# A change to a kernel

A Trainium2 kernel in raw Bass. Each change is traced through the code before it is run; then its result is given, and at the end why.

## The inputs

From the reference program:

~~~python
kernel_name = 'mk_gnn_preln_d4_gnn_r8_9b9afd'
~~~

The reference program's inputs, by name, type and shape:

~~~text
x: float32 [1250, 512]
src: int32 [20000]
dst: int32 [20000]
L0_gnn_W_l: float32 [512, 512]
L0_gnn_b_l: float32 [512]
L0_gnn_W_r: float32 [512, 512]
L0_gnn_gamma: float32 [512]
L0_gnn_beta: float32 [512]
L1_gnn_norm1_g: float32 [512]
L1_gnn_norm1_b: float32 [512]
L1_gnn_norm2_g: float32 [512]
L1_gnn_norm2_b: float32 [512]
L1_gnn_W_conv: float32 [512, 512]
L1_gnn_b_conv: float32 [512]
L1_gnn_Wq: float32 [512, 512]
L1_gnn_Wk: float32 [512, 512]
L1_gnn_Wv: float32 [512, 512]
L1_gnn_Wo: float32 [512, 512]
L1_gnn_proj: float32 [256, 64]
L2_gnn_Ws: float32 [8, 512, 64]
L2_gnn_Wb: float32 [8, 64]
L2_gnn_a_w: float32 [8, 128]
L2_gnn_a_b: float32 [8]
L3_gnn_W: float32 [512, 1536]
~~~

## The kernel

This version passes the check below. Parts that the changes do not touch are left out, as marked.

~~~python
from contextlib import ExitStack
import concourse.bass as bass
from concourse import mybir
ALU = mybir.AluOpType
ACT = mybir.ActivationFunctionType
AX = mybir.AxisListType.X
F32, BF16, F16 = mybir.dt.float32, mybir.dt.bfloat16, mybir.dt.float16
I32, I16 = mybir.dt.int32, mybir.dt.int16
RMAX = bass.bass_isa.ReduceOp.max
N, E, D = 1250, 20000, 512
TILES, ROWS = 10, 125
KD = D // 128
CHUNK = 125
CHUNKS = 4
GROUPS = E // (CHUNKS * CHUNK)
H, DH = 8, 64
VA = DH + 1
NPERF, MPERF = 256, 256
PB = NPERF // 128
# ... lines 20 to 25 left out
HEAD_HALF = 5
LEAD = 16
# ... lines 28 to 34 left out
QUAD = 4
BARRED = 2.0 ** 100
HINT = 2.0 ** -25
FLOOR = -18.0
# ... lines 39 to 44 left out
def block_at(ps, rows, t):
    at = 512 * (t // 4) + ROWS * (t % 4)
# ... lines 47 to 51 left out
def gnn_program(nc, a, out, layers=4):
    ctx = ExitStack()
    with ctx:
# ... lines 55 to 62 left out
        cntT = sb("cntT", [128, TILES, N], I16)
# ... lines 64 to 76 left out
        hint_c = sb("hint_c", [128, 1])
        barred_c = sb("barred_c", [128, 1])
# ... lines 79 to 92 left out
        scl1 = sb("scl1", [128, KD])
        shf1 = sb("shf1", [128, KD])
# ... lines 95 to 114 left out
        fold = sb("fold", [128, DH])
# ... lines 116 to 121 left out
        AW = 31808
        arena = sb("arena", [128, AW])
        def region(off, shape, dt=F32):
            n = 1
            for s in shape:
                n *= s
            words = (n * SIZE[dt] + 3) // 4
            assert off + words <= AW, (off, words)
            v = arena[:, off:off + words]
            if dt != F32:
                v = v.bitcast(dt)
            if len(shape) == 2:
                v = v.rearrange("p (a b) -> p a b", a=shape[0])
            if len(shape) == 3:
                v = v.rearrange("p (a b c) -> p a b c", a=shape[0], b=shape[1])
            if len(shape) == 4:
                v = v.rearrange("p (a b c d) -> p a b c d", a=shape[0], b=shape[1], c=shape[2])
            return v
        h_nm = region(0, [TILES, D])
        hT = region(6250, [KD, N])
        rdeg_b = region(11250, [N])
        pos_b = region(12500, [N])
        h_pair = [region(2560 * i, [TILES, D], F16) for i in range(2)]
        G = 13750
# ... lines 146 to 149 left out
        iota_h = region(G + 3900, [N], F16)
# ... lines 151 to 161 left out
        aggT = region(G, [KD, N])
        yT = region(G + 5000, [KD, N])
# ... lines 164 to 166 left out
        cntT_16 = [region(G + 14750 + 625 * i, [N], F16) for i in range(2)]
        oT = region(G + 16800, [KD, NPERF])
# ... lines 169 to 172 left out
        attnT = region(G + 1024, [KD, NPERF])
        sq = region(G + 4096, [2, KD * NPERF])
        kf = region(G + 4096, [H, PB * MPERF])
        qkT = region(G + 8192, [2, KD * NPERF])
        qfT = region(G + 10300, [H, PB * NPERF])
        v_perf = region(G + 16800, [PB, H, VA])
# ... lines 179 to 197 stand in the diff
        hT3 = region(5120, [KD, N])
        w_k, w_q, w_v = [region(10120 + 2048 * i, [KD, D]) for i in range(3)]
# ... lines 200 to 209 stand in the diff
        psS = [small[:, 0:512], small[:, 512:1024]]
        def shift_ps(h):
            return psW[1][0:3 * TILES, 1024:1024 + ROWS] if h == 0 else small[0:3 * TILES, 384:384 + ROWS]
        turned_a = psW[1][0:ROWS, 0:1024].rearrange("p (b c) -> p b c", b=2)[:, :, 0:4 * ROWS].rearrange("p b (c i) -> p b c i", i=ROWS)
# ... lines 214 to 219 left out
        def acc_view(ps):
            return ps[0:ROWS, 0:1024].rearrange("p (u c) -> p u c", u=2)[:, :, 0:HEAD_HALF * VA].rearrange(
                "p u (t d) -> p u t d", d=VA)
        names = """ident_set w_gat_in sel_set x_in edges_in vec_in w_in wv_in wo_in edges_f32 edges_turned
# ... lines 224 to 226 left out
            x_plus_h h1_made h_split cT_wide cT_used lo_wide lo_made lo_used agg_full agg_read w_turned
# ... lines 228 to 230 left out
            atT_out o_full o_out conv_full conv_out wx_full wx_out wa_made c_full
            c_out rows_full rows_out rows_kept cols_turned cols_out gat_w_in ln_made none_made hi_made lo_made2 bb0_in bb1_in
            tb0_in tb1_in max2_made shift_made shift_turned shift_row shift_kept shift_lo_in shift_hi_in masked2
            relu2_made z2_made exp2_made used2 acc2_full acc2_out turned2 ones_set acc_read proj3_full proj3_1 proj3_out v3_full v3_hi v3_out
            stack0_set stack1_set w_maxed w_spread fit_set log_set score3_full score3_read max3_made exp3_made turned3a turned3b
            hi3a hi3b lo3a lo3b pv3_full o3_out folded3 waits_taken var_ready root_out dve_done stored phase_done pool_done""".split()
        S = {n: sem(n) for n in names}
# ... lines 238 to 248 left out
        def after(eng, signal, count):
            if not isinstance(count, int) or count > 0:
                eng.wait_ge(S[signal], count)
        def split_cols(eng, done, dst, rest, src):
            part = [dst[:, i, :] if len(dst.shape) == 3 else dst[:, :, i, :] for i in range(3)]
            done(eng.tensor_copy(part[0], src))
            done(eng.tensor_tensor(rest, src, part[0], ALU.subtract))
            done(eng.tensor_copy(part[1], rest))
            return eng.tensor_tensor(part[2], rest, part[1], ALU.subtract)
# ... lines 258 to 260 left out
        def _(sp):
# ... lines 262 to 273 left out
            for r in range(2):
                sp.dma_start(proj_nat[:, :, DH * r:DH * r + DH],
# ... lines 276 to 279 left out
            sp.dma_start(w_b, a["L1_gnn_Wk"].rearrange(rows, p=128)).then_inc(S["w_in"], 16)
            sp.dma_start(wv, a["L1_gnn_Wv"].rearrange(rows, p=128)).then_inc(S["wv_in"], 16)
            sp.dma_start(wo, a["L1_gnn_Wo"].rearrange(rows, p=128)).then_inc(S["wo_in"], 16)
            phase_end(sp, 3)
# ... lines 284 to 290 stand in the diff
            phase_end(sp, 4)
            def sources_in(h):
                sp.dma_start(b_bc[h % 2], rows_kept[H + h, :].partition_broadcast(128)).then_inc(S[f"bb{h % 2}_in"], 16)
            def targets_in(h):
                sp.dma_start(t_bc[h % 2], rows_kept[h, :].partition_broadcast(128)).then_inc(S[f"tb{h % 2}_in"], 16)
            def shift_in(h, signal, lo, hi):
                parts3 = shift_kept[h, :].rearrange("(r i) -> r i", r=3)
                sp.dma_start(ln_hi[ROWS:128, lo:hi, :], parts3.unsqueeze(1).to_broadcast([3, hi - lo, N])).then_inc(S[signal], 16)
# ... lines 299 to 309 stand in the diff
                sp.wait_ge(S["shift_kept"], 16 * (h + 1))
                if h >= 1:
                    sp.wait_ge(S["masked2"], TILES * (h - 1) + HEAD_HALF)
                shift_in(h, "shift_lo_in", 0, HEAD_HALF)
                if 1 <= h < H - 1:
                    sp.wait_ge(S["relu2_made"], TILES * h)
                    targets_in(h + 1)
                if h + 2 < H:
                    sp.wait_ge(S["max2_made"], TILES * (h + 1))
                    sources_in(h + 2)
                if h >= 1:
                    sp.wait_ge(S["masked2"], TILES * h)
                shift_in(h, "shift_hi_in", HEAD_HALF, TILES)
# ... lines 323 to 327 left out
            def stack(h):
                g, b, own = h // 2, h % 2, slice(DH * (h % 2), DH * (h % 2) + DH)
                for dst, src in ((q_both[b][0:DH, :], q_hi), (q_both[b][DH:128, :], q_lo), (k_both[b][0:DH, :], k_hi),
                                 (k_both[b][DH:128, :], k_hi), (k_rest[b][0:DH, :], k_lo)):
                    sp.dma_start(dst, src[own, g, :]).then_inc(S[f"stack{b}_set"], 16)
# ... lines 333 to 342 left out
            for n, part in ((18, slice(0, D - DH)), (20, slice(D - DH, D))):
                sp.wait_ge(S["acc_read"], H + n)
                sp.dma_start(rows_out[:, :, part], x_nm[0:ROWS, :, part]).then_inc(S["stored"], 16)
# ... lines 346 to 348 left out
        def _(pool):
# ... lines 350 to 354 left out
            pool.memset(bar_c[:, :], BARRED).then_inc(S["bars_set"], 1)
# ... lines 356 to 381 left out
            for t in range(TILES):
                pool.wait_ge(S["h_made"], t + 1)
                pool.tensor_tensor(x_nm[0:ROWS, t, :], x_nm[0:ROWS, t, :], h32[t % RING][0:ROWS, :], ALU.add).then_inc(S["x_plus_h"], 1)
# ... lines 385 to 390 left out
            pool.memset(v_gat[0:ROWS, :, :, DH], 1.0).then_inc(S["ones_set"], 1)
# ... lines 392 to 407 left out
        def _(act):
            def copy(dst, src, **k):
                return act.activation(dst, src, ACT.Copy, **k)
            for n in range(2 * KD):
                act.wait_ge(S["w_turned"], n + 1)
                w = (w_a, w_b)[n // KD]
                copy(w[:, n % KD, :], psW[n % 2][:, 512 * (n // 2 % 3):512 * (n // 2 % 3) + 512]).then_inc(S["w_turn_read"], 1)
            def turned_counts(t, r):
# ... lines 416 to 419 left out
                copy(cntT[0:ROWS, lo:hi, t * ROWS:(t + 1) * ROWS], src).then_inc(S["counts_turn_read"], 1)
            for t in range(TILES):
# ... lines 422 to 426 left out
                copy(cnt_f[t % 3][0:ROWS, :], psW[t % 2][0:ROWS, 0:N], accum_out=deg_col[0:ROWS, t:t + 1]).then_inc(S["counts_f32"], 1)
                if t == 0:
                    act.wait_ge(S["bars_set"], 1)
                act.activation(mask[0:ROWS, t, :], psW[t % 2][0:ROWS, 0:N], ACT.Relu, bias=bar_c[0:ROWS, :], scale=-BARRED).then_inc(S["mask_made"], 1)
# ... lines 431 to 436 left out
            copy(row_sb[:, :], psS[1][0:3 * TILES, 0:ROWS]).then_inc(S["deg_row_out"], 1)
# ... lines 438 to 442 left out
            def scale_y(func):
                for half in range(2):
                    nodes = slice(half * HEAD_HALF * ROWS, (half + 1) * HEAD_HALF * ROWS)
                    for f in range(KD):
                        act.activation(yT[:, f, nodes], yT[:, f, nodes], func, bias=shf[:, f:f + 1],
                                       scale=scl[:, f:f + 1]).then_inc(S["y_scaled"], 1)
# ... lines 449 to 451 left out
            def relu_norm(l):
                take_root(ROWS, TILES)
                act.wait_ge(S["ln_ready"], l + 1)
                for t in range(TILES):
# ... lines 456 to 461 left out
                    act.activation(dst, x_nm[0:ROWS, t, :], ACT.Relu, bias=nbias[0:ROWS, t:t + 1],
                                   scale=rstd[0:ROWS, t:t + 1]).then_inc(S["h_made"], 1)
# ... lines 464 to 467 left out
            def widen(l, big):
                for half in range(2):
                    for j in range(TILES):
# ... lines 471 to 473 left out
                        elif n >= TILES:
                            act.wait_ge(S["agg_full"], 2 * l + half)
                        copy(cntT_16[j % 2][0:ROWS, :], cntT[0:ROWS, j, :]).then_inc(S["cT_wide"], 1)
                    with act.If(big > 0):
                        for j in range(TILES):
                            n = TILES * (2 * l + half) + j
                            if j >= 2:
                                act.wait_ge(S["lo_used"], n - 1)
# ... lines 482 to 487 stand in the diff
            widen(0, big)
            act.wait_ge(S["vec_in"], 16 * 10)
            act.wait_ge(S["x_plus_h"], TILES)
            for f in range(KD):
                act.wait_ge(S["y_full"], f + 1)
                act.activation(yT[:, f, :], psW[f % 2][:, 0:N], ACT.Identity, bias=bl_c[:, f:f + 1]).then_inc(S["y_out"], 1)
# ... lines 494 to 497 left out
            if layers >= 2:
                relu_norm(1)
                take_root(128, KD)
                for r in range(2):
                    act.wait_ge(S["qk_full"], r + 1)
                    act.mul(qkT[:, r, :], psW[r][:, 0:KD * NPERF], DH ** -0.25).then_inc(S["qk_out"], 1)
                act.wait_ge(S["proj_turned"], 1)
                copy(projT[:, :], psW[1][:, 1024:1024 + MPERF]).then_inc(S["proj_out"], 1)
                act.wait_ge(S["kbias_set"], 1)
                for h in range(H):
                    for b in range(PB):
                        e = act.activation(kf[:, h, MPERF * b:MPERF * b + MPERF], head_bank(h)[:, MPERF * b:MPERF * b + MPERF],
                                           ACT.Exp, bias=kbias[:, h, b:b + 1])
                    e.then_inc(S["kf_exp"], 1)
                for h in range(H):
                    act.wait_ge(S["uq_max"], h + 1)
                    for b in range(PB):
                        e = act.activation(qf[:, h, MPERF * b:MPERF * b + MPERF], head_bank(h)[:, MPERF * b:MPERF * b + MPERF],
                                           ACT.Exp, bias=qbias[:, h, b:b + 1])
                    e.then_inc(S["qf_exp"], 1)
                for h in range(H):
                    act.wait_ge(S["qf_turned"], h + 1)
                    copy(qfT[:, h, :], psS[h % 2][:, :]).then_inc(S["qfT_out"], 1)
                act.wait_ge(S["at_turned"], 1)
                copy(attnT.rearrange("p k n -> p (k n)"), psW[0][:, 0:KD * NPERF]).then_inc(S["atT_out"], 1)
                act.wait_ge(S["o_full"], 1)
# ... lines 524 to 547 stand in the diff
                    copy(w_row[:, :], shift_ps(h)).then_inc(S["shift_row"], 1)
                def positive_part(n):
                    h, t = divmod(n, TILES)
                    act.wait_ge(S[f"tb{h % 2}_in"], 16 * (h // 2 + 1))
                    after(act, "used2", n - RINGS + 1)
                    act.activation(ring[n % RINGS][0:ROWS, :], t_bc[h % 2][0:ROWS, :], ACT.Relu, scale=0.8,
                                   bias=b08[0:ROWS, h, t:t + 1]).then_inc(S["relu2_made"], 1)
                def acc_out(h):
                    after(act, "turned2", h)
# ... lines 557 to 571 stand in the diff
                positive_part(0)
                positive_part(1)
                for n in range(H * TILES):
                    h, t = divmod(n, TILES)
# ... lines 576 to 579 left out
                    act.activation(row, row, ACT.Exp, bias=b02[0:ROWS, h, t:t + 1]).then_inc(S["exp2_made"], 1)
# ... lines 581 to 586 left out
            if layers >= 4:
                relu_norm(3)
                for t in range(TILES):
# ... lines 590 to 592 left out
                    act.activation(v_pair[0:ROWS, t, :, 0, :], psS[t % 2][0:ROWS, :].rearrange("p (h d) -> p h d", h=H), ACT.Copy,
                                   scale=fit[0:ROWS, 0:1]).then_inc(S["v3_hi"], 1)
                for n in range(2 * KD):
                    act.wait_ge(S["proj3_full"], n + 1)
                    act.activation((k_hi, q_hi)[n // KD][:, n % KD, :], psW[n % 2][:, 0:N], ACT.Copy,
                                   scale=fit[:, 1 + n // KD:2 + n // KD]).then_inc(S["proj3_1"], 1)
                def upper(n):
                    pair, s = n // 2, n % 2
                    dst = turned[pair % 2][0:ROWS, :, s, :]
                    act.wait_ge(S["turned3a"], n + 1)
                    if s == 0:
                        after(act, "pv3_full", pair - 1)
                    act.mul(dst[:, 0:8, :].rearrange("p (b c) i -> p b c i", b=2), turned_a, UP).then_inc(S["hi3a"], 1)
                    act.wait_ge(S["turned3b"], n + 1)
                    act.mul(dst[:, 8:10, :], turned_b, UP).then_inc(S["hi3b"], 1)
                for n in range(H * TILES + 5):
                    if n >= 6 and n % 2 == 0:
# ... lines 610 to 616 stand in the diff
                        act.wait_ge(S["max3_made"], n + 1)
                        row = row3[n % ROWS3][0:ROWS, :]
                        act.activation(row, row, ACT.Exp, bias=neg_max[0:ROWS, n % TILES:n % TILES + 1], scale=unit[0:ROWS, 0:1],
                                       accum_out=den3[0:ROWS, n:n + 1]).then_inc(S["exp3_made"], 1)
            phase_end(act, 6)
        @block.vector
        def _(dve):
            done = Order(dve, S["dve_done"])
            tt, ts, stt = dve.tensor_tensor, dve.tensor_scalar, dve.scalar_tensor_tensor
# ... lines 626 to 647 left out
            done(ts(tile_hi, tile_lo, float(ROWS), None, ALU.add))
            done(tt(flag[0], largest, tile_lo.unsqueeze(2).to_broadcast(shape), ALU.is_ge))
            done(tt(flag[1], smallest, tile_hi.unsqueeze(2).to_broadcast(shape), ALU.is_lt))
            done(tt(flag[0], flag[0], flag[1], ALU.mult))
            done(tt(flag[1], flag[0], up, ALU.mult))
            done(dve.tensor_reduce(hi, flag[1], AX, ALU.max))
            done(tt(flag[1], flag[0], down, ALU.mult))
# ... lines 655 to 688 left out
            def rsqrt(dst, var):
                rows, cols = dst.shape
                ts(var_eps[0:rows, 0:cols], var, EPS, None, ALU.add).then_inc(S["var_ready"], 1)
# ... lines 692 to 694 left out
            def ln_stats(l):
# ... lines 696 to 702 left out
                stt(nbias[0:ROWS, :], mv[0:ROWS, :, 0], -1.0, rstd[0:ROWS, :], ALU.mult, ALU.mult).then_inc(S["ln_ready"], 1)
                for t in range(TILES):
                    dve.wait_ge(S["h_turned"], TILES * l + t + 1)
                    dve.tensor_copy((hT if l < 3 else hT3)[:, :, t * ROWS:(t + 1) * ROWS], psS[t % 2][:, 0:KD * ROWS].rearrange("p (k c) -> p k c", k=KD)).then_inc(S["hT_made"], 1)
                    if l < 2:
                        dve.wait_ge(S["h1_made"], TILES * l + t + 1)
                        stt(h_pair[1][0:ROWS, t, :], h32[t % RING][0:ROWS, :], HS, h_pair[0][0:ROWS, t, :], ALU.mult, ALU.subtract).then_inc(S["h_split"], 1)
            def low_counts(l, half, big):
                with dve.If(big > 0):
                    for j in range(TILES):
                        dve.wait_ge(S["lo_wide"], TILES * (2 * l + half) + j + 1)
                        tt(cntT_16[j % 2][0:ROWS, :], cntT[0:ROWS, j, :], cntT_16[j % 2][0:ROWS, :], ALU.subtract).then_inc(S["lo_made"], 1)
            def bn_over_nodes(src, ready, gamma, beta, s_out, b_out):
# ... lines 716 to 720 left out
                for f in range(KD):
                    s = dve.bn_aggr(bnv[:, f, :], bns[:, f, :, :].rearrange("p c s -> p (c s)"))
                done(s)
                rsqrt(s_out[:, :], bnv[:, :, 1])
# ... lines 725 to 730 stand in the diff
                    tt(x_nm[0:ROWS, t, :], x_nm[0:ROWS, t, :], psS[t % 2][0:ROWS, :], ALU.add).then_inc(S["x_updated"], 1)
                    if t >= 1:
                        dve.wait_ge(S["x_updated"], base + t)
                        x_stats(t - 1)
                dve.wait_ge(S["x_updated"], base + TILES)
            def sums(h, signal, steps):
                dve.wait_ge(S[signal], steps)
                acc = acc_view(small)
                rd = rden[0:ROWS, :]
                rd2 = rd.rearrange("p (u t) -> p u t", u=2)
                done(ts(rd2, acc[:, :, :, DH], TINY, None, ALU.max))
                done(dve.reciprocal(rd, rd))
                done(tt(head_sum[0:ROWS, :, :, :], acc[:, :, :, 0:DH], rd2.unsqueeze(3).to_broadcast([ROWS, 2, HEAD_HALF, DH]), ALU.mult))
                xs = x_nm[0:ROWS, :, :].rearrange("p t (h d) -> p t h d", h=H)[:, :, h, :]
                tt(xs, xs, head_sum[0:ROWS, :, :, :].rearrange("p u t d -> p (u t) d"), ALU.add).then_inc(S["acc_read"], 1)
# ... lines 746 to 748 left out
            done(blocks_out(dve.tensor_copy, pos_b, psW[0], 128))
            done(dve.tensor_reduce(bnd[:, 0, 0:1], pos_b[0:1, :], AX, ALU.max))
            done(ts(bnd[:, 0, 0:1], bnd[:, 0, 0:1], EXACT16, None, ALU.is_gt))
            done(dve.tensor_copy(bounds_i[:, 3 * TILES:3 * TILES + 1], bnd[:, 0, 0:1]))
            phase_end(dve, 1)
            big = has_big_count(dve)
            ln_stats(0)
            done(ts(rdeg_b, pos_b, 1.0, None, ALU.max))
            done(dve.reciprocal(rdeg_b, rdeg_b))
            done(ts(rdeg_b, rdeg_b, 1.0 / HS, None, ALU.mult))
            done(ts(pos_b, pos_b, 1.0, None, ALU.min))
            for k in range(KD):
                if k % 2 == 0:
                    low_counts(0, k // 2, big)
                    dve.wait_ge(S["agg_full"], k // 2 + 1)
                tt(aggT[:, k, :], psW[k % 2][:, 0:N], rdeg_b, ALU.mult).then_inc(S["agg_read"], 1)
            dve.wait_ge(S["vec_in"], 16 * 10)
            bn_over_nodes(yT, lambda f: dve.wait_ge(S["y_out"], f + 1), ga0_c, be0_c, scl, shf).then_inc(S["y_stats"], 1)
# ... lines 767 to 769 left out
            if layers >= 2:
                ln_stats(1)
                bn_over_nodes(hT, lambda f: dve.wait_ge(S["hT_made"], TILES * 2), g1_c, b1_c, scl1, shf1).then_inc(S["bn1_ready"], 1)
                done(dve.memset(v_perf[:, :, :, DH:VA], 1.0))
                dve.wait_ge(S["v_full"], 1)
                for b in range(PB):
                    c = dve.tensor_copy(v_perf[:, b, :, 0:DH], psS[b][:, :].rearrange("p (h d) -> p h d", h=H))
                c.then_inc(S["v_out"], 1)
                dve.wait_ge(S["qk_out"], 2)
                tt(sq, qkT, qkT, ALU.mult).then_inc(S["sq_made"], 1)
# ... lines 780 to 789 left out
                stt(kbias[:, :, :], kdiag[:, :, :], -1.0, kmaxa[:, :].unsqueeze(2).to_broadcast([128, H, PB]),
                    ALU.mult, ALU.subtract).then_inc(S["kbias_set"], 1)
                for h in range(H):
                    dve.wait_ge(S["kf_exp"], h + 1)
                    ts(kf[:, h, :], kf[:, h, :], MPERF ** -0.5, KEPS, ALU.mult, ALU.add).then_inc(S["kf_made"], 1)
                for h in range(H):
                    dve.wait_ge(S["uq_full"], h + 1)
                    done(dve.tensor_reduce(qmax[:, h, :], head_bank(h).rearrange("p (b m) -> p b m", b=PB), AX, ALU.max))
                    stt(qbias[:, h, :], qdiag[:, h, :], -1.0, qmax[:, h, :], ALU.mult, ALU.subtract).then_inc(S["uq_max"], 1)
                for h in range(H):
                    dve.wait_ge(S["qf_exp"], h + 1)
                    ts(qf[:, h, :], qf[:, h, :], MPERF ** -0.5, KEPS, ALU.mult, ALU.add).then_inc(S["qf_made"], 1)
                for h in range(H):
                    dve.wait_ge(S["kv_full"], h + 1)
                    dve.tensor_copy(kv_perf[:, h, :, :], psW[h % 2][:, 0:PB * VA].rearrange("p (b d) -> p b d", b=PB)).then_inc(S["kv_out"], 1)
                for h in range(H):
                    dve.wait_ge(S["at_full"], h + 1)
                    at = psW[h % 2][:, 512:512 + PB * VA].rearrange("p (b d) -> p b d", b=PB)
                    done(ts(pz[:, h, :], at[:, :, DH], KEPS, None, ALU.add))
                    done(dve.reciprocal(pz[:, h, :], pz[:, h, :]))
# ... lines 810 to 824 stand in the diff
                        done(tt(prod, w_gat[:, k, :, :], half, ALU.mult))
# ... lines 826 to 856 stand in the diff
                       ALU.add).then_inc(S["wx_out"], 1)
                def largest_source(q):
                    h, i = divmod(q, TILES)
                    if i == 0:
                        dve.wait_ge(S[f"bb{h % 2}_in"], 16 * (h // 2 + 1))
                        after(dve, "shift_made", h - 1)
                    after(dve, "max2_made", q)
                    take_wait()
# ... lines 865 to 886 stand in the diff
                    dve.wait_ge(S["relu2_made"], n + 1)
                    tt(row, psW[0][0:ROWS, 0:N], row, ALU.add).then_inc(S["z2_made"], 1)
                    if n + LEAD < H * TILES:
                        largest_source(n + LEAD)
                    if n % TILES == 4 and n >= TILES:
                        sums(n // TILES - 1, "turned2", n // TILES)
                    if n >= H * TILES - TILES:
                        t = n - (H - 1) * TILES
                        if t == 0:
                            dve.wait_ge(S["max2_made"], H * TILES)
                        tt(log_tile(t)[0:ROWS, :], ln_hi[0:ROWS, t, :], ln_lo[0:ROWS, t, :], ALU.subtract).then_inc(S["log_set"], 1)
                sums(H - 1, "turned2", H)
                SUM_STEPS = 3
            phase_end(dve, 5)
            if layers >= 4:
                ln_stats(3)
# ... lines 903 to 907 left out
                done(ts(w_all[:, :], w_all[:, :], float(D), LEAST, ALU.mult, ALU.max))
                done(dve.reciprocal(fit[:, :], w_all[:, :]))
                ts(fit[:, :], fit[:, :], TOP16, None, ALU.mult).then_inc(S["fit_set"], 1)
                dve.wait_ge(S["fit_set"], 1)
                done(tt(unit[:, 3:4], fit[:, 1:2], fit[:, 2:3], ALU.mult))
                done(ts(unit[:, 1:2], unit[:, 3:4], DH ** 0.5, None, ALU.mult))
                done(dve.reciprocal(unit[:, 0:1], unit[:, 1:2]))
                done(ts(unit[:, 2:3], unit[:, 0:1], -1.0, None, ALU.mult))
                done(ts(unit[:, 3:4], fit[:, 0:1], UP, None, ALU.mult))
                def scaled_logs(t):
                    dve.wait_ge(S["log_set"], t + 1)
                    return ts(log_tile(t)[0:ROWS, :], log_tile(t)[0:ROWS, :], unit[0:ROWS, 1:2], LOWEST, ALU.mult, ALU.max)
                for t in range(TILES):
                    dve.wait_ge(S["v3_hi"], t + 1)
                    stt(v_pair[0:ROWS, t, :, 1, :], psS[t % 2][0:ROWS, :].rearrange("p (h d) -> p h d", h=H), fit[0:ROWS, 0:1],
                        v_pair[0:ROWS, t, :, 0, :], ALU.mult, ALU.subtract).then_inc(S["v3_out"], 1)
                    scaled_logs(t).then_inc(S["log_set"], 1)
                for n in range(2 * KD):
                    hi, lo = ((k_hi, k_lo), (q_hi, q_lo))[n // KD]
                    dve.wait_ge(S["proj3_1"], n + 1)
                    stt(lo[:, n % KD, :], psW[n % 2][:, 0:N], fit[:, 1 + n // KD:2 + n // KD], hi[:, n % KD, :],
                        ALU.mult, ALU.subtract).then_inc(S["proj3_out"], 1)
                def lower(n):
                    dst = turned[n // 2 % 2][0:ROWS, :, :, :]
# ... lines 932 to 934 left out
                    stt(wide(2 + s), turned_a, UP, wide(s), ALU.mult, ALU.subtract).then_inc(S["lo3a"], 1)
                    dve.wait_ge(S["hi3b"], n + 1)
                    stt(dst[:, 8:10, 2 + s, :], turned_b, UP, dst[:, 8:10, s, :], ALU.mult, ALU.subtract).then_inc(S["lo3b"], 1)
                def add_quad(q):
# ... lines 939 to 942 left out
                    for i in range(QUAD):
                        h, t = divmod(QUAD * q + i, TILES)
                        own = x_nm[0:ROWS, t, DH * h:DH * h + DH]
                        at = 512 + DH * (QUAD * (q % 2) + i)
                        m = stt(own, small[0:ROWS, at:at + DH], den3[0:ROWS, QUAD * q + i:QUAD * q + i + 1], own, ALU.mult, ALU.add)
                    m.then_inc(S["acc_read"], 1)
                dve.wait_ge(S["log_set"], 2 * TILES)
                for n in range(H * TILES + 2):
                    if n < H * TILES:
# ... lines 952 to 955 left out
                        dve.tensor_tensor_reduce(row3[n % ROWS3][0:ROWS, :], psW[0][0:ROWS, 0:N], log_tile(t)[0:ROWS, :], 1.0, LOWEST,
                                                 ALU.add, ALU.max, mcol[0:ROWS, t:t + 1]).then_inc(S["score3_read"], 1)
                        dve.wait_ge(S["score3_read"], n + 1)
                        ts(neg_max[0:ROWS, t:t + 1], mcol[0:ROWS, t:t + 1], unit[0:ROWS, 2:3], CAP, ALU.mult, ALU.min).then_inc(S["max3_made"], 1)
# ... lines 960 to 966 left out
        def _(pe):
# ... lines 968 to 973 left out
            for s in range(2):
                for g in range(CHUNKS):
                    at = (CHUNKS * s + g) * GROUPS
# ... lines 977 to 983 left out
            for n in range(2 * KD):
# ... lines 985 to 987 left out
                for o in range(KD):
                    at = 512 * (n // 2 % 3) + 128 * o
# ... lines 990 to 1051 left out
            def aggregate(l, big):
                def tile(half, j, start):
                    for kk in range(2):
                        k = 2 * half + kk
                        if start and half == 1:
                            pe.wait_ge(S["agg_read"], l * KD + kk + 1)
# ... lines 1058 to 1062 left out
                for half in range(2):
# ... lines 1064 to 1073 left out
                    m.then_inc(S["agg_full"], 1)
            def turn_back(base):
                for t in range(TILES):
                    if t % HEAD_HALF == 0:
                        pe.wait_ge(S["y_scaled"], KD * (2 * (base // TILES) + t // HEAD_HALF + 1))
# ... lines 1079 to 1083 left out
            big = has_big_count(pe)
            turn_h(0)
            aggregate(0, big)
            for f in range(KD):
                pe.wait_ge(*((S["y_out"], f - 1) if f >= 2 else (S["agg_read"], KD - 1 + f)))
                for k in range(2 * KD):
                    w, r = ((w_b, hT), (w_a, aggT))[k // KD]
                    if f == 0 and k == KD:
                        pe.wait_ge(S["agg_read"], KD)
# ... lines 1093 to 1096 left out
            if layers >= 2:
# ... lines 1098 to 1116 left out
                for r in range(2):
                    for hh in range(H // 2):
                        for b in range(PB):
                            at = 2 * ((r * H // 2 + hh) * PB + b)
# ... lines 1121 to 1124 left out
                def features(r, h):
                    p = slice(DH * (h % 2), DH * (h % 2) + DH)
                    for b in range(PB):
                        at = NPERF * (h // 2) + 128 * b
# ... lines 1129 to 1168 left out
                for k in range(KD):
                    for b in range(PB):
                        m = turn(psW[0][:, NPERF * k + 128 * b:NPERF * k + 128 * b + 128], attn[:, b, 128 * k:128 * k + 128], 128)
# ... lines 1172 to 1174 left out
                for f in range(KD):
                    for k in range(KD):
                        m = pe.matmul(psW[1][:, NPERF * f:NPERF * f + NPERF], wo[:, k, 128 * f:128 * f + 128], attnT[:, k, :],
# ... lines 1178 to 1180 left out
                aggregate(1, big)
                pe.wait_ge(S["w_in"], 16 * 5)
                for f in range(KD):
                    if f >= 2:
                        pe.wait_ge(S["conv_out"], f - 1)
                    if f == 0:
                        pe.wait_ge(S["agg_read"], 2 * KD - 1)
                    for k in range(KD):
                        if f == 0 and k == KD - 1:
                            pe.wait_ge(S["agg_read"], 2 * KD)
                        m = wide_matmul(pe, psW[f % 2], 128, w_a[:, k, 128 * f:128 * f + 128], aggT[:, k, :], k == 0, k == KD - 1)
# ... lines 1192 to 1196 left out
            if layers >= 3:
# ... lines 1198 to 1201 left out
                for k in range(KD):
                    m = wide_matmul(pe, psW[0], 2 * H, wa[:, k, :], hT[:, k, :], k == 0, k == KD - 1)
                m.then_inc(S["rows_full"], 1)
                for t in range(TILES):
                    if t >= 2:
                        pe.wait_ge(S["wx_out"], t - 1)
                    for k in range(KD):
# ... lines 1209 to 1215 stand in the diff
                        m.then_inc(S["cols_turned"], 1)
                def shift_turn(h):
                    pe.wait_ge(S["shift_made"], h + 1)
                    pe.matmul(shift_ps(h), parts[0:ROWS, :, :].rearrange("p r t -> p (r t)"), ident_bf[0:ROWS, 0:ROWS],
                              start=True, stop=True).then_inc(S["shift_turned"], 1)
                def barred(n):
                    h, t = divmod(n, TILES)
                    if t % HEAD_HALF == 0:
                        pe.wait_ge(S["shift_hi_in" if t else "shift_lo_in"], 16 * (h + 1))
                    if n == 0:
                        pe.wait_ge(S["lo_made2"], TILES)
                    after(pe, "z2_made", n)
                    for lo, hi in PIECES:
                        pe.matmul(psW[0][0:ROWS, lo:hi], sel_w[:, 0:ROWS], ln_hi[:, t, lo:hi], start=True, stop=False)
                    for lo, hi in PIECES:
                        m = pe.matmul(psW[0][0:ROWS, lo:hi], ident_neg[0:ROWS, 0:ROWS], ln_lo[0:ROWS, t, lo:hi], start=False, stop=True)
                    m.then_inc(S["masked2"], 1)
                def weigh2(n):
                    h, t = divmod(n, TILES)
                    pe.wait_ge(S["exp2_made"], n + 1)
                    for c, (lo, hi) in enumerate(PIECES):
                        if t == 0 and h >= 1:
                            pe.wait_ge(S["acc2_out"], 3 * (h - 1) + c + 1)
                        m = pe.matmul(psW[1][0:VA, lo:hi], v_gat[0:ROWS, t, h, :], ring[n % RINGS][0:ROWS, lo:hi],
# ... lines 1240 to 1243 left out
                def turn_out(h):
                    pe.wait_ge(S["acc2_out"], 3 * (h + 1))
                    after(pe, "acc_read", h)
                    for t in range(TILES):
                        m = turn(acc_view(small)[:, t // HEAD_HALF, t % HEAD_HALF, :], o_rows[0:VA, t * ROWS:(t + 1) * ROWS], VA)
                    m.then_inc(S["turned2"], 1)
                pe.wait_ge(S["wx_out"], TILES)
# ... lines 1251 to 1270 left out
            if layers >= 4:
# ... lines 1272 to 1287 left out
                def score(n):
# ... lines 1289 to 1291 left out
                    after(pe, "score3_read", n)
                    own = slice(t * ROWS, (t + 1) * ROWS)
                    b = h % 2
                    wide_matmul(pe, psW[0], ROWS, q_both[b][:, own], k_both[b], True, False)
                    wide_matmul(pe, psW[0], ROWS, q_both[b][0:DH, own], k_rest[b][0:DH, :], False, True).then_inc(S["score3_full"], 1)
                def turn_tile(n):
                    row = row3[n % ROWS3]
                    pe.wait_ge(S["exp3_made"], n + 1)
                    after(pe, "lo3a", n)
# ... lines 1301 to 1303 left out
                    after(pe, "lo3b", n)
# ... lines 1305 to 1307 left out
                def weigh_pair(pair, blocks):
                    h = 2 * pair // TILES
                    if blocks[0] == 0:
# ... lines 1311 to 1318 stand in the diff
                    pe.wait_ge(S["o3_out"], pair + 1)
                    q = pair // 2
# ... lines 1321 to 1329 stand in the diff
                pe.wait_ge(S["acc_read"], H)
                score(0)
                for n in range(H * TILES + 5):
                    if 2 <= n < H * TILES + 2:
# ... lines 1334 to 1361 left out
~~~

## The check

Each version is built for the chip and then run in the instruction-level simulator with its race detector on. The run must end, and the outputs must be finite and agree with the reference within bounds. A version can fail by a data race, a semaphore race, a deadlock, NaN or inf, wrong values, a read of memory that it has not written, or a refusal by the build. The simulator fills memory that was never written with NaN and refuses most reads of bytes that still belong to an earlier tile. The race detector takes semaphore waits and drains, with what follows from them, as order. Queue order serves between TensorE's matmuls and transposes, except in the row-tile case below; on another engine it does not order a compute instruction's write after an earlier compute instruction's read, whatever the distance. It also counts as data races, when nothing orders them, two engines on one PSUM bank and 32-partition quadrant, reads included; two matmuls from different row tiles of one tiling mode into one bank and quadrant; and two Pool instructions in which different Q7 cores both read or both write the same 16 partitions, the cores being counted from each operand's start partition. A wait on an engine's compute instruction covers its earlier compute instructions. Most reads of SBUF or PSUM bytes last written under another tensor's name are refused, padding included.

## Change 1, to the kernel above

~~~diff
--- before.py
+++ after.py
@@ -179,19 +179,19 @@
         kv_perf = region(G + 8192, [H, PB, VA])
         h_gat = region(G + 6250, [TILES, D])
         ln_hi = region(0, [TILES, N], BF16)
-        ln_lo = region(G, [TILES, N], F16)
+        ln_lo = cntT[:, :, :].bitcast(F16)
         ln_row = [region(o, [N]) for o in (11250, 5000)]
         none_row = [region(12500 + 625 * i, [N], BF16) for i in range(2)]
-        v_gat = region(G + 6250, [TILES, H, VA])
+        v_gat = region(G + 5000, [TILES, H, VA])
         w_gat = region(G + 12700, [KD, H, DH])
-        a_rows = region(G + 14750, [H, 2 * DH])
-        wb_row = region(G + 15774, [H, DH])
-        prod = region(G + 16286, [H, DH])
+        a_rows = region(G + 8750, [H, 2 * DH])
+        wb_row = region(G + 16000, [H, DH])
+        prod = region(G + 7500, [H, DH])
         ab_row = region(G + 18050, [H])
         tb_rows = region(G + 16800, [N])
-        b_bc = [region(o, [N]) for o in (G + 11450, G + 12700)]
-        t_bc = [region(G + 13950 + 1250 * i, [N]) for i in range(2)]
-        junk = region(G + 16450, [N], BF16)
+        b_bc = [region(G + 1250 * i, [N]) for i in range(2)]
+        t_bc = [region(G + 2500 + 1250 * i, [N]) for i in range(2)]
+        junk = region(G + 16512, [N], BF16)
         ring = [region(6250 + 1250 * i, [N]) for i in range(RINGS)]
         o_rows = region(12500, [N])
         mask = cnt[:, :, :].bitcast(BF16)
@@ -200,10 +200,13 @@
         k_hi, k_lo, q_hi, q_lo = [region(o, [KD, N], F16) for o in (0, 2500, 21504, 24004)]
         v_pair = region(16384, [TILES, H, 2, DH], F16)
         q_both, k_both, k_rest = [[region(10120 + 1875 * b + 625 * i, [N], F16) for b in range(2)] for i in range(3)]
-        o_wide = [region(13870 + 500 * i, [2, 2 * ROWS]) for i in range(2)]
+        o_sum = [region(13870 + 250 * i, [2 * ROWS]) for i in range(2)]
         turned = [region(5120 + 2500 * i, [TILES, 4, ROWS], F16) for i in range(2)]
         row3 = [region(26504 + 1250 * i, [N]) for i in range(ROWS3)]
+        log_last = region(AW - N, [N])
         def log_tile(t):
+            if t == TILES - 1:
+                return log_last
             return (cnt, cntT)[t // HEAD_HALF][:, :, :].rearrange("p t n -> p (t n)").bitcast(F32)[:, N * (t % HEAD_HALF):N * (t % HEAD_HALF) + N]
         psW = [ctx.enter_context(nc.psum_tensor(f"wide{i}", [128, 1536], F32)) for i in range(2)]
         small = ctx.enter_context(nc.psum_tensor("small", [128, 1024], F32))
@@ -284,7 +287,6 @@
             sp.dma_start(w_a, a["L1_gnn_W_conv"].rearrange(rows, p=128)).then_inc(S["w_in"], 16)
             for k in range(KD):
                 sp.dma_start(w_gat[:, k, :, :], a["L2_gnn_Ws"][:, 128 * k:128 * k + 128, :].rearrange("h p d -> p h d")).then_inc(S["w_gat_in"], 16)
-            sp.wait_ge(S["agg_full"], 4)
             sp.dma_start(wb_row.rearrange("p h d -> p (h d)"), a["L2_gnn_Wb"].rearrange("h d -> (h d)").partition_broadcast(128)).then_inc(S["gat_w_in"], 16)
             sp.dma_start(a_rows.rearrange("p h d -> p (h d)"), a["L2_gnn_a_w"].rearrange("h d -> (h d)").partition_broadcast(128)).then_inc(S["gat_w_in"], 16)
             sp.dma_start(ab_row, a["L2_gnn_a_b"].partition_broadcast(128)).then_inc(S["gat_w_in"], 16)
@@ -299,11 +301,10 @@
             sp.wait_ge(S["rows_out"], 1)
             sp.dma_start(rows_kept, tb_rows[0:2 * H, :]).then_inc(S["rows_kept"], 16)
             sp.wait_ge(S["rows_kept"], 16)
-            sources_in(0)
-            sp.wait_ge(S["wx_out"], TILES)
-            targets_in(0)
-            sources_in(1)
-            targets_in(1)
+            for h in range(2):
+                sources_in(h)
+            for h in range(2):
+                targets_in(h)
             for h in range(H):
                 sp.wait_ge(S["shift_row"], h + 1)
                 sp.dma_start(shift_kept[h, :].rearrange("(q c) -> q c", c=ROWS), w_row[:, :]).then_inc(S["shift_kept"], 16)
@@ -482,6 +483,13 @@
                             else:
                                 act.wait_ge(S["cT_used"], TILES * (2 * l + half) + TILES - 1 + j)
                             copy(cntT_16[j % 2][0:ROWS, :], cntT[0:ROWS, j, :]).then_inc(S["lo_wide"], 1)
+            def log_counts(t):
+                own, pair = ln_row[t % 2 if t < TILES - 1 else 0], none_row[t % 2]
+                after(act, "lo_made2", t - 1 if t < TILES - 1 else t)
+                act.activation(own[0:ROWS, :], cntT[0:ROWS, t, :], ACT.Ln, bias=hint_c[0:ROWS, :]).then_inc(S["ln_made"], 1)
+                after(act, "hi_made", t - 1)
+                act.activation(pair[0:ROWS, :], cntT[0:ROWS, t, :], ACT.Identity, bias=barred_c[0:ROWS, :],
+                               scale=BARRED).then_inc(S["none_made"], 1)
             phase_end(act, 1)
             big = has_big_count(act)
             relu_norm(0)
@@ -524,24 +532,22 @@
                 copy(oT.rearrange("p k n -> p (k n)"), psW[1][:, 0:KD * NPERF]).then_inc(S["o_out"], 1)
                 phase_end(act, 3)
                 widen(1, big)
+                act.wait_ge(S["agg_full"], 4)
+                act.wait_ge(S["agg_read"], 2 * KD)
                 for f in range(KD):
+                    log_counts(2 * f)
+                    log_counts(2 * f + 1)
                     act.wait_ge(S["conv_full"], f + 1)
                     act.activation(yT[:, f, :], psW[f % 2][:, 0:N], ACT.Relu, bias=bc_c[:, f:f + 1]).then_inc(S["conv_out"], 1)
                 take_root(128, KD)
                 act.wait_ge(S["y_stats"], 2)
                 scale_y(ACT.Identity)
+                log_counts(TILES - 2)
             else:
                 phase_end(act, 3)
             phase_end(act, 4)
             if layers >= 3:
                 relu_norm(2)
-                def log_counts(t):
-                    own, pair = ln_row[t % 2 if t < TILES - 1 else 0], none_row[t % 2]
-                    after(act, "lo_made2", t - 1 if t < TILES - 1 else t)
-                    act.activation(own[0:ROWS, :], cntT[0:ROWS, t, :], ACT.Ln, bias=hint_c[0:ROWS, :]).then_inc(S["ln_made"], 1)
-                    after(act, "hi_made", t - 1)
-                    act.activation(pair[0:ROWS, :], cntT[0:ROWS, t, :], ACT.Identity, bias=barred_c[0:ROWS, :],
-                                   scale=BARRED).then_inc(S["none_made"], 1)
                 def shift_out(h):
                     act.wait_ge(S["shift_turned"], h + 1)
                     after(act, "shift_kept", 16 * h)
@@ -557,15 +563,12 @@
                     for c, (lo, hi) in enumerate(PIECES):
                         act.wait_ge(*((S["acc2_full"], 2 * h + c + 1) if c < 2 else (S["used2"], TILES * (h + 1))))
                         copy(o_rows[0:VA, lo:hi], psW[1][0:VA, lo:hi]).then_inc(S["acc2_out"], 1)
-                log_counts(0)
-                log_counts(1)
+                log_counts(TILES - 1)
                 act.wait_ge(S["c_full"], 1)
                 copy(c_col[:, :], psW[1][0:2 * H, 512:513]).then_inc(S["c_out"], 1)
                 act.wait_ge(S["c_out"], 1)
                 act.wait_ge(S["rows_full"], 1)
                 act.activation(tb_rows[0:2 * H, :], psW[0][0:2 * H, 0:N], ACT.Identity, bias=c_col[:, :]).then_inc(S["rows_out"], 1)
-                for t in range(2, TILES):
-                    log_counts(t)
                 shift_out(0)
                 act.wait_ge(S["cols_out"], 1)
                 act.wait_ge(S["lo_made2"], TILES)
@@ -610,7 +613,7 @@
                         pair = (n - 6) // 2
                         act.wait_ge(S["pv3_full"], pair + 1)
                         after(act, "folded3", pair - 1)
-                        copy(o_wide[pair % 2].rearrange("p s c -> p (s c)"), small[:, 0:4 * ROWS]).then_inc(S["o3_out"], 1)
+                        copy(o_sum[pair % 2], small[:, 0:2 * ROWS]).then_inc(S["o3_out"], 1)
                     if 2 <= n < H * TILES + 2:
                         upper(n - 2)
                     if n < H * TILES:
@@ -725,6 +728,14 @@
                 done(tt(s_out[:, :], s_out[:, :], gamma, ALU.mult))
                 done(tt(b_out[:, :], bnv[:, :, 0], s_out[:, :], ALU.mult))
                 return tt(b_out[:, :], beta, b_out[:, :], ALU.subtract)
+            def log_parts(t):
+                own, pair = ln_row[t % 2 if t < TILES - 1 else 0][0:ROWS, :], none_row[t % 2][0:ROWS, :]
+                dve.wait_ge(S["ln_made"], t + 1)
+                dve.wait_ge(S["none_made"], t + 1)
+                after(dve, "lo_made2", t if t >= 8 else 0)
+                tt(ln_hi[0:ROWS, t, :], own, pair, ALU.min).then_inc(S["hi_made"], 1)
+                dve.wait_ge(S["hi_made"], t + 1)
+                stt(ln_lo[0:ROWS, t, :], ln_hi[0:ROWS, t, :], FLOOR, own, ALU.max, ALU.subtract).then_inc(S["lo_made2"], 1)
             def add_back(base):
                 for t in range(TILES):
                     dve.wait_ge(S["z_turned"], base + t + 1)
@@ -810,15 +821,6 @@
                     tt(attn[:, :, h * DH:(h + 1) * DH], at[:, :, 0:DH], pz[:, h, :].unsqueeze(2).to_broadcast([128, PB, DH]),
                        ALU.mult).then_inc(S["at_out"], 1)
                 phase_end(dve, 3)
-                for k in range(KD):
-                    if k % 2 == 0:
-                        low_counts(1, k // 2, big)
-                        dve.wait_ge(S["agg_full"], 2 + k // 2 + 1)
-                    done(stt(aggT[:, k, :], psW[k % 2][:, 0:N], scl1[:, k:k + 1], rdeg_b, ALU.mult, ALU.mult))
-                    stt(aggT[:, k, :], pos_b, shf1[:, k:k + 1], aggT[:, k, :], ALU.mult, ALU.add).then_inc(S["agg_read"], 1)
-                for f in range(KD):
-                    tt(hT[:, f, 0:NPERF], hT[:, f, 0:NPERF], oT[:, f, :], ALU.add)
-                    done(ts(hT[:, f, NPERF:N], hT[:, f, NPERF:N], oT[:, f, NPERF - 1:NPERF], None, ALU.add))
                 def score_weights(r):
                     own, half = slice(H * r, H * r + H), a_rows[:, :, DH * r:DH * r + DH]
                     for k in range(KD):
@@ -826,31 +828,34 @@
                         done(dve.tensor_reduce(wa[:, k, own], prod, AX, ALU.add))
                     done(tt(prod, wb_row, half, ALU.mult))
                     return dve.tensor_reduce(c16[:, own], prod, AX, ALU.add)
-                def add_conv(f):
-                    dve.wait_ge(S["conv_out"], f + 1)
-                    done(tt(yT[:, f, :], yT[:, f, :], hT[:, f, :], ALU.add))
-                    if f == 0:
+                for f in range(KD):
+                    tt(hT[:, f, 0:NPERF], hT[:, f, 0:NPERF], oT[:, f, :], ALU.add)
+                    done(ts(hT[:, f, NPERF:N], hT[:, f, NPERF:N], oT[:, f, NPERF - 1:NPERF], None, ALU.add))
+                for k in range(KD):
+                    if k == KD // 2:
                         dve.wait_ge(S["w_gat_in"], 16 * KD)
                         dve.wait_ge(S["gat_w_in"], 48)
                         done(score_weights(0))
                         done(tt(c16[:, 0:H], c16[:, 0:H], ab_row, ALU.add))
-                    if f == 1:
                         score_weights(1).then_inc(S["wa_made"], 1)
+                    if k % 2 == 0:
+                        low_counts(1, k // 2, big)
+                        dve.wait_ge(S["agg_full"], 2 + k // 2 + 1)
+                    done(stt(aggT[:, k, :], psW[k % 2][:, 0:N], scl1[:, k:k + 1], rdeg_b, ALU.mult, ALU.mult))
+                    stt(aggT[:, k, :], pos_b, shf1[:, k:k + 1], aggT[:, k, :], ALU.mult, ALU.add).then_inc(S["agg_read"], 1)
+                def add_conv(f):
+                    for t in range(max(2 * f - 1, 0), 2 * f + 1):
+                        log_parts(t)
+                    dve.wait_ge(S["conv_out"], f + 1)
+                    done(tt(yT[:, f, :], yT[:, f, :], hT[:, f, :], ALU.add))
                 bn_over_nodes(yT, add_conv, g2_c, b2_c, scl, shf).then_inc(S["y_stats"], 1)
+                log_parts(2 * KD - 1)
                 add_back(TILES)
             else:
                 phase_end(dve, 3)
             phase_end(dve, 4)
             if layers >= 3:
                 ln_stats(2)
-                def log_parts(t):
-                    own, pair = ln_row[t % 2 if t < TILES - 1 else 0][0:ROWS, :], none_row[t % 2][0:ROWS, :]
-                    dve.wait_ge(S["ln_made"], t + 1)
-                    dve.wait_ge(S["none_made"], t + 1)
-                    after(dve, "lo_made2", t if t >= 8 else 0)
-                    tt(ln_hi[0:ROWS, t, :], own, pair, ALU.min).then_inc(S["hi_made"], 1)
-                    dve.wait_ge(S["hi_made"], t + 1)
-                    stt(ln_lo[0:ROWS, t, :], ln_hi[0:ROWS, t, :], FLOOR, own, ALU.max, ALU.subtract).then_inc(S["lo_made2"], 1)
                 def values(t):
                     dve.wait_ge(S["wx_full"], t + 1)
                     tt(v_gat[0:ROWS, t, :, 0:DH], psS[t % 2][0:ROWS, :].rearrange("p (h d) -> p h d", h=H), wb_row[0:ROWS, :, :],
@@ -865,22 +870,19 @@
                     dve.tensor_tensor_reduce(junk[0:ROWS, :], b_bc[h % 2][0:ROWS, :], mask[0:ROWS, i, :], 1.0, 2 * NEG, ALU.subtract, ALU.max,
                                              b_max[0:ROWS, h % 2, i:i + 1]).then_inc(S["max2_made"], 1)
                 dve.wait_ge(S["gat_w_in"], 48)
-                for t in range(HEAD_HALF):
-                    log_parts(t)
-                    values(t)
+                log_parts(TILES - 2)
+                log_parts(TILES - 1)
+                values(0)
                 dve.wait_ge(S["cols_turned"], 1)
                 cols = psW[1][0:ROWS, 0:TILES * 2 * H].rearrange("p (t q) -> p q t", t=TILES)
                 dve.tensor_copy(tcol[0:ROWS, :, :], cols[:, 0:H, :])
                 ts(b08[0:ROWS, :, :], cols[:, H:2 * H, :], 0.8, None, ALU.mult)
                 ts(b02[0:ROWS, :, :], cols[:, H:2 * H, :], 0.2, None, ALU.mult).then_inc(S["cols_out"], 1)
-                for t in range(TILES):
-                    largest_source(t)
-                    if t % 2 == 1:
-                        values(HEAD_HALF + t // 2)
-                for t in range(HEAD_HALF, TILES):
-                    log_parts(t)
-                for q in range(TILES, LEAD):
+                values(1)
+                for q in range(LEAD):
                     largest_source(q)
+                    if q % 2 == 1:
+                        values(2 + q // 2)
                 for n in range(H * TILES):
                     row = ring[n % RINGS][0:ROWS, :]
                     dve.wait_ge(S["masked2"], n + 1)
@@ -1209,7 +1211,7 @@
                         m = pe.matmul(psS[t % 2][0:ROWS, :], hT[:, k, t * ROWS:(t + 1) * ROWS],
                                       w_gat[:, k, :, :].rearrange("p h d -> p (h d)"), start=(k == 0), stop=(k == KD - 1))
                     m.then_inc(S["wx_full"], 1)
-                    if t == 2:
+                    if t == 0:
                         pe.wait_ge(S["rows_out"], 1)
                         for i in range(TILES):
                             m = turn(psW[1][0:ROWS, 2 * H * i:2 * H * i + 2 * H], tb_rows[0:2 * H, i * ROWS:(i + 1) * ROWS], 2 * H)
@@ -1311,8 +1313,10 @@
                         pe.wait_ge(S["lo3b"], 2 * pair + 2)
                         after(pe, "o3_out", pair)
                     for j in blocks:
-                        m = pe.matmul(small[:, 0:4 * ROWS], v_pair[0:ROWS, j, h, :, :].rearrange("p c d -> p (c d)"),
-                                      turned[pair % 2][0:ROWS, j, :, :].rearrange("p c i -> p (c i)"), start=(j == 0), stop=(j == TILES - 1))
+                        for part in range(2):
+                            m = pe.matmul(small[:, 0:2 * ROWS], v_pair[0:ROWS, j, h, :, :].rearrange("p c d -> p (c d)"),
+                                          turned[pair % 2][0:ROWS, j, 2 * part:2 * part + 2, :].rearrange("p c i -> p (c i)"),
+                                          start=(j == 0 and part == 0), stop=(j == TILES - 1 and part == 1))
                     if blocks[-1] == TILES - 1:
                         m.then_inc(S["pv3_full"], 1)
                 def fold_pair(pair):
@@ -1321,9 +1325,7 @@
                     after(pe, "acc_read", H + q - 1 if q >= 2 else 0)
                     for s in range(2):
                         at = 512 + DH * (QUAD * (q % 2) + 2 * (pair % 2) + s)
-                        for part in range(2):
-                            m = pe.matmul(small[0:ROWS, at:at + DH], o_wide[pair % 2][:, part, s * ROWS:(s + 1) * ROWS], fold[:, :],
-                                          start=(part == 0), stop=(part == 1))
+                        m = pe.matmul(small[0:ROWS, at:at + DH], o_sum[pair % 2][:, s * ROWS:(s + 1) * ROWS], fold[:, :], start=True, stop=True)
                     m.then_inc(S["folded3"], 1)
                 pe.wait_ge(S["proj3_out"], 2 * KD)
                 pe.wait_ge(S["v3_out"], TILES)
~~~

### Trace

1. Hunks in order.
- Hunk 1: `ln_lo` becomes a view of `cntT`; `v_gat`, `a_rows`, `wb_row`, `prod`, `b_bc`, `t_bc` and `junk` move inside the arena.
- Hunk 2: `o_wide` becomes `o_sum`; `log_tile(9)` becomes `log_last` at words 30558..31808.
- Hunk 3: SP drops `agg_full` 4 before the `gat_w_in` loads.
- Hunk 4: SP drops the `wx_out` wait before `targets_in(0)`.
- Hunks 5-7: `log_counts` 0..8 move into ACT's layer-1 part and 9 after `relu_norm(2)`.
- Hunk 8: ACT copies 250 columns instead of 500.
- Hunks 9-12: `log_parts` 0..7 move into the DVE conv part; `score_weights` moves to k == 2; the hT + oT sums move up; `values` is interleaved with `largest_source`.
- Hunk 13: the PE turns the columns at t == 0.
- Hunks 14, 15: the two parts accumulate in PSUM; the fold is one matmul.

2. Arena bounds, G = 13750. `v_gat` covers G+5000..10200, `a_rows` G+8750..9774, `prod` G+7500..8012, `wb_row` G+16000..16512, `junk` G+16512..17137. `cntT_16` ends at G+14750+1250 = G+16000, so `wb_row` no longer shares bytes with it and neither does `a_rows`. Dropping the `agg_full` wait therefore exposes no `cntT_16` bytes. `a_rows` and `prod` lie in `yT` (G+5000..10000). Can conv overwrite them early? The first `yT` write needs `conv_full` 1, and the last k step of its matmuls waits `agg_read` 8. DVE reaches that count after `score_weights` at k == 2 and several `done` calls. Closed by `pe.wait_ge(S["agg_read"], 2 * KD)`.

3. Early log rows. `ln_row[0]` at 11250 is `rdeg_b`, and `none_row` at 12500 is `pos_b`. ACT waits `agg_read` 2*KD before the first log, after their last reads. `ln_row[1]` at 5000..6250 touches the tail of `h_pair[1]` (to 5120), and ACT waits `agg_full` 4. `ln_hi` at 0..6250 is written only after `ln_made`, which comes later. Where `hint_c` and `barred_c` are set is left out.

4. In-place `ln_lo`: 1250 F16 per tile is 2500 bytes, the same bytes as `cntT[t]`. DVE waits `ln_made` t+1 and `none_made` t+1 before it writes, so both ACT reads are over. The `widen` reads are earlier on ACT, and a wait covers earlier instructions. The last `low_counts` is followed by `done` calls. Closed.

5. Deadlock in the new order? At f = 0 ACT makes logs 0 and 1, while DVE consumes 0 and then waits `conv_out` 1, which ACT gives. At f = 1 ACT log 2 needs `lo_made2` 1 and log 3 needs 2; DVE handles 1 and 2. At f = 3 ACT logs 6 and 7 need `lo_made2` 5 and 6, which DVE gives from parts 4 and 5. `log_parts(7)` follows. Log 8 needs 7. Log 9 needs `lo_made2` 9, given by `log_parts(8)` after `ln_stats(2)`, which needs only `relu_norm(2)`, before log 9 on ACT. No cycle.

6. Lost waits on `hT`. Ring slots start at 6250, over `hT`. Formerly `lo_made2` 10 came after all `values`, and `targets_in(0)` followed `wx_out`. Can `positive_part(0)` now overwrite `hT` under the value matmuls? ACT first runs `shift_out(0)`, which waits `shift_turned`. The PE issues its value matmuls and `pe.wait_ge(S["wx_out"], TILES)` before the later stage, where the call to `shift_turn` sits in omitted lines; `def shift_turn` itself follows the value loop, so any call of it also follows all those matmuls. Closed by `act.wait_ge(S["shift_turned"], h + 1)`.

7. `b_bc` and `t_bc` occupy G..G+5000, the old `aggT`, whose conv readers were finished a phase earlier. `junk` shares words with `tb_rows`; the first `largest_source` follows `bb0_in`, after the `rows_kept` DMA, and the column turn is over by `cols_turned`. Closed.

8. The accumulation in `small[:, 0:250]`: start only at j = 0, part 0; the second part adds to the same columns. 10 × 2 matmuls form one group in one bank. `o_sum` holds 250 words per slot at 13870 and 14120. The fold over 128 partitions then gives the same sum. Closed.

9. `log_tile` now shares bytes with `ln_lo`. `log_tile(t)` for t = 5..8 lies in `cntT` at bytes 5000(t-5)..5000(t-4), which is `ln_lo` tiles 2(t-5) and 2(t-5)+1. In the last head DVE runs `tt(log_tile(t)[0:ROWS, :], ln_hi[0:ROWS, t, :], ln_lo[0:ROWS, t, :], ALU.subtract)`, reading `ln_lo[t]`. PE reads of the overwritten tiles are ordered by `masked2` n+1. DVE's own earlier reads need a wait too, since queue order on this engine does not put a write after a read.
- t = 5 overwrites tiles 0 and 1; t = 6 overwrites 2 and 3. The `done` calls of `sums` at n = 74 stand between. Ordered.
- t = 7 (n = 77) overwrites 4 and 5. The read of tile 5 is at n = 75, before z2 of n = 76. `masked2` 78 comes from `barred(77)`, which waited `z2_made` 77, hence z2 of n = 76. Ordered.
- t = 8 (n = 78) overwrites bytes 15000..20000, tiles 6 and 7. Tile 6 was read at n = 76, before z2 of 77; ordered by `masked2` 79.
- Tile 7 (bytes 17500..20000) was read at n = 77, after z2 of n = 77. `masked2` 79 rests on `z2_made` 78, incremented before that read was issued.

10. Does anything else cover that read? The `relu2_made` 79 wait leads back through `used2` and `exp2_made` only to older z2. `largest_source` stops at n + 16 < 80, that is n = 63. `sums` runs at n = 74 and after the loop. The read's own `log_set` increment is not waited on until layer 3. So only z2 of n = 78 stands between the read of `ln_lo[7]` and the write of `log_tile(8)`, with no wait on the read. By contrast `log_parts` uses `after(dve, "lo_made2", t if t >= 8 else 0)` for exactly this kind of overlap. The Trainium skill's Vector engine page likewise warns that the DRAIN is no data-visibility fence.

11. `log_last` avoids the self-overlap of tile 9 at n = 79; it meets `junk` and `tb_rows` bytes, whose uses end before `max2_made` 80. Its distance from `row3` depends on `ROWS3`, which is left out.

12. Ranking: the order of the moved stages, the PSUM sum and the lost `hT` waits close. The write of `log_tile(8)` over `ln_lo[7]` has no order after the previous DVE read on any schedule. The forecast is a data race reported in the last head of layer 2.

Verdict before the run: it fails with a data race (chance of passing: 10 in 100).

### Result

The version failed with a data race.

~~~text
RaceCondition: Single-core race (core 0)
WRITE(cntT) without proper synchronization with prior op READ(cntT) which is DVE instruction #1071, but this WRITE is only synchronized with DVE instructions through #1070.
Prior Instruction I-5073 : DVE TensorTensor out=[dt.float32@cntT_set+2500:[[6250, 125], [1, 1250]]] in=[dt.bfloat16@arena_set+8750:[[63616, 125], [1, 1250]], dt.float16@cntT_set+8750:[[12500, 125], [1, 1250]]] op=AluOpType.subtract  update:S[log_set]++1
Current Instruction I-5077 : DVE TensorTensor out=[dt.float32@cntT_set+3750:[[6250, 125], [1, 1250]]] in=[dt.bfloat16@arena_set+10000:[[63616, 125], [1, 1250]], dt.float16@cntT_set+10000:[[12500, 125], [1, 1250]]] op=AluOpType.subtract  update:S[log_set]++1
~~~

## Trying a fix

Step 9 found it, with step 10 closing the other covers. I-5073, DVE #1071, is t = 7 reading `ln_lo[7]` at +8750; I-5077 is t = 8 writing +3750, synchronized only through #1070. The write needs a wait on that read's `log_set` increment, count 8.

~~~diff
--- before.py
+++ after.py
@@ -897,4 +897,5 @@
                         if t == 0:
                             dve.wait_ge(S["max2_made"], H * TILES)
+                        after(dve, "log_set", t)
                         tt(log_tile(t)[0:ROWS, :], ln_hi[0:ROWS, t, :], ln_lo[0:ROWS, t, :], ALU.subtract).then_inc(S["log_set"], 1)
                 sums(H - 1, "turned2", H)
~~~

At t = 8 the wait for `log_set` 8 covers the read at t = 7, so the write over `ln_lo[7]` is ordered. Every count was given by an earlier DVE instruction, so no deadlock arises, and t = 0 skips the wait. What remains is layer 3, which the first fault may have hidden: `o_sum`, the two-part PSUM sum, and the distance of `log_last` from `row3`, which rests on the unprinted `ROWS3`. The accumulation looks sound, so a pass is likely. Chance of passing: 86 in 100.

The patched version passed the check.

The run confirms that the race is gone and that no second fault showed in the check; the patched version was not run on a chip. The wait at t = 8 cures the fault. The waits at t = 1 to 7 and t = 9 are not needed: tiles 0 to 4 are written into `cnt` after the wait for `max2_made` 80, step 9 shows the writes of tiles 5 to 7 ordered, and tile 9 goes to `log_last`. A wait at t = 8 alone would do, and it need not be on `log_set`: `z2_made` 79 belongs to a DVE instruction after the read, so a wait for it would cover the read too. The change is kept whole.

## Why change 1 failed

The deciding rule is the check's: on DVE, queue order does not put a write after an earlier read, so there an overwrite needs a wait or a drain that reaches the last read. Before the change, `ln_lo` was `region(G, [TILES, N], F16)`, apart from `cntT`, so no `log_tile` write fell on it.

A chip is likely unharmed: the Trainium skill's PSUM page calls VectorE's queue strict FIFO, and a full 1250-column add separates the pair. It was not run on a chip.

The trace in hindsight. Steps 9 and 10 decided it, and they hold: the byte overlap, the `masked2` 79 chain ending at `z2_made` 78, and the unwaited `log_set`.

Step 5 is false in one phrase: `ln_stats(2)` "needs only `relu_norm(2)`". It also waits on `h_turned`, `TILES * l + t + 1`, that is 21 to 30. The conclusion of no cycle stands for the check.

Step 3 left open where `hint_c` and `barred_c` are set, step 6 where `shift_turn` is called, and step 11 the value of `ROWS3`. The patched version's pass settles these for the check. The trace named no second fault, and none showed.

To carry over. When a buffer is moved into memory that later results also overwrite, work out for each write which older tiles it covers, and find a wait or a drain that reaches the last read of those tiles, or a later compute instruction of the reading engine. One that stops at an instruction before that read does not serve. In this check, among compute instructions, queue order alone serves only between TensorE's matmuls and transposes, except for two matmuls from different row tiles of one tiling mode into one bank and quadrant.
